# A change to a kernel

A Trainium2 kernel in Tile for eight cores. Each change is traced through the code before it is run; then its result is given, and at the end why.

## The inputs

From the reference program:

~~~python
kernel_name = 'mk_adaln_d1_jaxref_r4_254cea'
~~~

The reference program's inputs, by name, type and shape, before any split over the cores:

~~~text
L0_attn_x: bfloat16 [4, 2048, 256]
L0_attn_qkv_w: bfloat16 [256, 768]
L0_attn_qkv_b: bfloat16 [768]
L0_attn_out_w: bfloat16 [256, 256]
L0_attn_out_b: bfloat16 [256]
L0_ffn_gate_w: bfloat16 [16, 256]
L0_ffn_gate_bias: bfloat16 [16]
L0_ffn_w1: bfloat16 [16, 192, 256]
L0_ffn_w2: bfloat16 [16, 256, 192]
L0_ffn_w3: bfloat16 [16, 192, 256]
L0_ffn_ws1: bfloat16 [192, 256]
L0_ffn_ws2: bfloat16 [256, 192]
L0_ffn_ws3: bfloat16 [192, 256]
L0_c: bfloat16 [4, 256]
L0_wmod: bfloat16 [256, 1536]
~~~

## The kernel

This version passes the check below. Parts that the changes do not touch are left out, as marked.

~~~python
import numpy as np
import ml_dtypes
from concourse import mybir
import concourse.bass as bass
BF = mybir.dt.bfloat16
F16 = mybir.dt.float16
F32 = mybir.dt.float32
I32 = mybir.dt.int32
ACT = mybir.ActivationFunctionType
OP = mybir.AluOpType
AX = mybir.AxisListType
EN = mybir.EngineType
B, T, D = 4, 2048, 256
H, HD = 16, 16
E, I = 16, 192
NCH = 4
MT = 26
BLK = [(0, 2), (2, 2), (4, 2), (6, 1), (7, 1)]
def input_shard_spec():
    ab = ("core_a", "core_b")
    return {"L0_attn_x": (ab, None, None), "L0_c": (ab, None)}
def _tables():
    bf = ml_dtypes.bfloat16
    inv = 1.0 / 10000.0 ** (np.arange(0, HD, 2, dtype=np.float32) / HD)
    fr = np.arange(T, dtype=np.float32)[:, None] * inv[None, :].astype(np.float32)
    rope = np.concatenate([np.sin(fr), np.cos(fr)], -1).astype(np.float32)
    S = rope[:, 0::2].T
    C = rope[:, 1::2].T
# ... lines 29 to 32 left out
    for par in range(2):
# ... lines 34 to 36 left out
        tab[par, :, 0] = np.tile(C16[:, perm], (8, 1))
        tab[par, :, 1] = np.tile(S16[:, perm], (8, 1))
        key = np.arange(128)
        for hf in range(2):
            q = 32 * hf + np.arange(32)
            hide = np.where(key[None, :] < 64, key[None, :] > q[:, None], par == 0)
            mask[par, :, hf, :] = np.tile(-1e30 * hide, (4, 1))
    p = np.arange(128)
# ... lines 45 to 48 left out
    misc[:, 136:168] = np.tile(np.eye(32), (4, 1))
    misc[:, :128] = np.eye(128)
    misc[:, 128:136] = (p[:, None] // 16) == np.arange(8)[None, :]
    sel = np.zeros((16, 24, 128), np.float32)
    for m in range(24):
        for half in range(2):
            e = (128 * m + 64 * half) // I
            sel[e, m, 64 * half : 64 * half + 64] = 1.0
    return sel.astype(bf), tab.astype(np.float16), mask.astype(bf), cols, misc.astype(bf), np.eye(128, dtype=np.float32)
def kernel(tc, ins, outs):
    nc = tc.nc
# ... lines 60 to 68 left out
    idx16 = np.zeros((128, 2, 16), np.int32)
    idx16[:] = 15 - np.arange(16)[None, None, :]
    idx4 = np.zeros((128, 8), np.int32)
    idx4[:] = 3 - (np.arange(8) % 4)[None, :]
    idx_d = nc.inline_tensor(np.concatenate([idx16.reshape(128, 32), idx4], 1), name="idxtab")
    comb_d = [nc.dram_tensor(f"comb_dram{c}", [E, 128 * nq], BF) for c, (_, nq) in enumerate(BLK)]
    from contextlib import ExitStack
    with ExitStack() as st:
# ... lines 77 to 84 left out
        pools = [st_pool.enter_context(tc.psum_pool(name="ps_s", bufs=1))]
        st.callback(lambda: st_pool.close())
        flip = [0]
        def gu(shape, dt, name):
            flip[0] ^= 1
            return ps_g.tile(shape, dt, name=name, tag="AB"[flip[0]])
        def gu_fixed(shape, dt, name, tag):
            return ps_g.tile(shape, dt, name=name, tag=tag)
# ... lines 93 to 95 left out
        def raw(shape, name, dt=BF):
            return rp.tile(shape, dt, name=name, tag="raw")
# ... lines 98 to 101 left out
        c_col = const.tile([128, 2], BF, name="c_col")
        nc.scalar.dma_start(out=c_col[:], in_=ins["L0_c"][0, :].rearrange("(k p) -> p k", p=128))
        wqkv = [raw([128, 768], f"wqkv{k}") for k in range(2)]
        wmod = const.tile([128, 2, 1536], BF, name="wmod")
        wmv = ins["L0_wmod"][:, :].rearrange("(k p) n -> p k n", p=128)
        rtab = const.tile([128, 2, T], F16, name="rtab")
# ... lines 108 to 116 left out
        miscs = const.tile([128, 168], BF, name="miscs")
# ... lines 118 to 121 left out
        colc = const.tile([128, 4], F32, name="colc")
        nc.gpsimd.dma_start(out=colc[:], in_=cols_d[:, :])
        maskt = const.tile([128, 2, 128], BF, name="maskt")
        xo = const.tile([128, 8, D], BF, name="xo")
        xo_v = x[:, :, :].rearrange("b (cq tt two i) d -> (b two) tt i cq d", two=2, i=64, tt=2)
        wo_raw = const.tile([128, 2, D], BF, name="wo_raw")
        obrow = const.tile([1, D], BF, name="obrow")
        gw_raw = const.tile([16, D], BF, name="gw_raw")
        gb16 = const.tile([128, E], BF, name="gb16")
        id32 = const.tile([128, 128], F32, name="id32")
        idxt = const.tile([128, 40], I32, name="idxt")
# ... lines 133 to 148 left out
        KT = const.tile([128, 2, T], F16, name="KT")
        QE = const.tile([128, 2, 1024], F16, name="QE")
        QO = const.tile([128, 2, 1024], F16, name="QO")
        pz = const.tile([128, 4, 512], BF, name="pz")
        nc.gpsimd.memset(pz[:], 0.0)
        V = const.tile([128, 16, H, 17], BF, name="V")
        w1T = const.tile([128, 2, MT * 128], BF, name="w1T")
        w3T = const.tile([128, 2, MT * 128], BF, name="w3T")
        w2T = const.tile([128, MT, D], BF, name="w2T")
        ones1 = const.tile([1, 128], BF, name="ones1")
        nc.vector.memset(ones1[:], 1.0)
        onec = const.tile([128, 1], BF, name="onec")
        nc.vector.memset(onec[:], 1.0)
        warm = const.tile([128, 512], BF, name="warm")
        nc.vector.memset(warm[:], 0.0)
        id16 = const.tile([128, 128], F16, name="id16")
        ones16 = const.tile([1, 128], F16, name="ones16")
        nc.vector.memset(ones16[:], 1.0)
        mhalf = const.tile([128, 16], F32, name="mhalf")
        nc.gpsimd.memset(mhalf[:], -0.5)
        nc.gpsimd.memset(V[:, :, :, 16:17], 1.0)
        wps = ps_y.tile([128, 512], F32, name="wps", tag="y")
        for _ in range(12):
            nc.tensor.matmul(wps[:], lhsT=warm[:, 0:128], rhs=warm[:], start=True, stop=True)
        ctan = const.tile([128, 2], F32, name="ctan")
        nc.scalar.activation(ctan[:], c_col[:], ACT.Tanh, scale=0.5)
        csil = const.tile([128, 2], BF, name="csil")
        chalf = const.tile([128, 2], F32, name="chalf")
        nc.vector.tensor_scalar(out=chalf[:], in0=c_col[:], scalar1=0.5, scalar2=None, op0=OP.mult)
        nc.vector.scalar_tensor_tensor(out=csil[:], in0=ctan[:], scalar=1.0, in1=chalf[:], op0=OP.add, op1=OP.mult)
        nc.vector.tensor_copy(out=id16[:], in_=identb)
        modc = const.tile([128, 12], F32, name="modc")
        opc = const.tile([128, 12], F32, name="opc")
        def mod_cols(j0, j1):
            mps = gu([128, j1 - j0], F32, "mps")
            for j in range(j0, j1):
                for k in range(2):
                    nc.tensor.matmul(mps[:, j - j0 : j - j0 + 1], lhsT=wmod[:, k, 128 * j : 128 * j + 128], rhs=csil[:, k : k + 1], start=(k == 0), stop=(k == 1))
            nc.vector.tensor_copy(out=modc[:, j0:j1], in_=mps[:])
            nc.vector.tensor_scalar(out=opc[:, j0:j1], in0=modc[:, j0:j1], scalar1=1.0, scalar2=None, op0=OP.add)
        mod_cols(0, 4)
        sab = const.tile([128, 2], BF, name="sab")
        nc.vector.tensor_copy(out=sab[:], in_=modc[:, 0:2])
        opn = const.tile([128, 2], F32, name="opn")
        nc.vector.tensor_scalar(out=opn[:], in0=opc[:, 2:4], scalar1=-1.0, scalar2=None, op0=OP.mult)
        Ws = const.tile([128, 2, 4, 256], F16, name="Ws")
        Wv = const.tile([128, 2, 256], F16, name="Wv")
        bcol = const.tile([128, 8], F32, name="bcol")
        bvb = const.tile([128, 2], F16, name="bvb")
        def perm_views(dst, src):
            d = dst.rearrange("p (qk ab) n -> p qk ab n", qk=2)
            sv = src.rearrange("p (h j two) -> p h two j", j=8, two=2)
            da = [d[:, qk, 0, :].rearrange("p (h two j) -> p h two j", two=2, j=8) for qk in range(2)]
            db = [d[:, qk, 1, :].rearrange("p (h two j) -> p h two j", two=2, j=8) for qk in range(2)]
            return sv, da, db
        def scale_w(k):
            sv, da, db = perm_views(Ws[:, k], wqkv[k][:, 0:512])
            sc, scn = opc[:, 2 + k : 3 + k], opn[:, k : k + 1]
            for qk in (1, 0):
                h = slice(16 * qk, 16 * qk + 16)
                if k == 0:
                    nc.vector.tensor_scalar(out=da[qk], in0=sv[:, h], scalar1=sc, scalar2=None, op0=OP.mult)
                    nc.vector.tensor_scalar(out=db[qk][:, :, 0, :], in0=sv[:, h, 1, :], scalar1=scn, scalar2=None, op0=OP.mult)
                    nc.vector.tensor_scalar(out=db[qk][:, :, 1, :], in0=sv[:, h, 0, :], scalar1=sc, scalar2=None, op0=OP.mult)
                else:
                    nc.scalar.mul(da[qk], sv[:, h], sc)
                    nc.scalar.mul(db[qk][:, :, 0, :], sv[:, h, 1, :], scn)
                    nc.scalar.mul(db[qk][:, :, 1, :], sv[:, h, 0, :], sc)
        def bias_rows():
            br5 = raw([1, 5, 256], "br5", F16)
            brs, bvr = br5[:, 0:4, :], br5[:, 4, :]
            for n0, n1 in ((0, 512), (512, 768)):
                br = gu([1, n1 - n0], F32, "br")
                for k in range(2):
                    nc.tensor.matmul(br[:], lhsT=sab[:, k : k + 1], rhs=wqkv[k][:, n0:n1], start=(k == 0), stop=False)
                nc.tensor.matmul(br[:], lhsT=ones1[:, 0:1], rhs=brow[:, n0:n1], start=False, stop=True)
                if n0 == 0:
                    sv, da, db = perm_views(brs, br[:])
                    for qk in range(2):
# ... lines 228 to 230 left out
                        nc.scalar.copy(db[qk][:, :, 1, :], sv[:, h, 0, :])
                else:
                    nc.scalar.copy(bvr, br[:])
            yield
            bps = gu([128, 10], F32, "bps")
            for j in range(10):
                src = brs[:, j // 2, 128 * (j % 2) : 128 * (j % 2) + 128] if j < 8 else bvr[:, 128 * (j - 8) : 128 * (j - 8) + 128]
                nc.tensor.matmul(bps[:, j : j + 1], lhsT=src, rhs=ones16[:, 0:1], start=True, stop=True)
            nc.vector.tensor_copy(out=bcol[:], in_=bps[:, 0:8])
            nc.vector.tensor_copy(out=bvb[:], in_=bps[:, 8:10])
        eps5 = 1e-5
        def proj(c):
# ... lines 243 to 245 left out
            xn = wk.tile([128, 4, D], F16, name="xn")
            mv = wk.tile([128, 4, 2], F32, name="mv")
            ve = wk.tile([128, 4], F32, name="ve")
            rs = wk.tile([128, 4], F32, name="rs")
            for hf in range(2):
                for t in range(2 * hf, 2 * hf + 2):
                    s6 = wk.tile([128, 6], F32, name="s6")
                    nc.vector.bn_stats(out=s6[:], in_=xt[c][:, t, :])
                    nc.vector.bn_aggr(out=mv[:, t, :], in_=s6[:])
                hs = slice(2 * hf, 2 * hf + 2)
                nc.vector.tensor_scalar(out=ve[:, hs], in0=mv[:, hs, 1], scalar1=eps5, scalar2=None, op0=OP.add)
                nc.gpsimd.tensor_tensor(out=rs[:, hs], in0=ve[:, hs], in1=mhalf[:, 0:2], op=OP.pow)
            yield
# ... lines 259 to 262 left out
            xnT = wk.tile([128, 2, 4, 128], F16, name="xnT")
            for hf in range(2):
                tp = gu([128, 2, 2, 128], F16, "tp")
                for t in range(2):
                    for k in range(2):
                        nc.tensor.transpose(tp[:, k, t, :], xn[:, 2 * hf + t, 128 * k : 128 * k + 128], id16[:])
                if hf == 1 and early:
                    nc.scalar.copy(xnT[:, :, 2:4, :], tp[:])
                else:
                    nc.vector.tensor_copy(out=xnT[:, :, 2 * hf : 2 * hf + 2, :], in_=tp[:])
            yield
            rto = rtab[:, :, cs].rearrange("p s (t f) -> p s t f", t=4)
            def q_part(g):
# ... lines 276 to 279 left out
                ta = wk.tile([128, 2, 256], F16, name="ta_q")
# ... lines 281 to 284 left out
                qs = wk.tile([128, 256], F16, name="qs")
                nc.vector.tensor_tensor(out=qs[:], in0=ta[:, 0], in1=ta[:, 1], op=OP.add)
                eng.tensor_scalar(out=QE[:, g, 256 * c : 256 * c + 256], in0=qs[:], scalar1=colc[:, 0:1], scalar2=None, op0=OP.mult)
                if early and g == 0:
                    qs0.append(qs)
                else:
                    eng.tensor_scalar(out=QO[:, g, 256 * c : 256 * c + 256], in0=qs[:], scalar1=colc[:, 1:2], scalar2=None, op0=OP.mult)
            def k_part(g):
                ta = wk.tile([128, 2, 512], F16, name="ta_k")
                for ab in range(2):
                    if ab and not early:
                        yield
                    k1 = gu([128, 512], F32, "k1")
# ... lines 298 to 301 left out
                nc.vector.tensor_tensor(out=KT[:, g, cs], in0=ta[:, 0], in1=ta[:, 1], op=OP.add)
                if False:
                    yield
            def v_part(t2):
                vp = gu([128, 2, 256], F32, "vp")
                for t in range(2):
                    for k in range(2):
                        nc.tensor.matmul(vp[:, t], lhsT=xnT[:, k, 2 * t2 + t, :], rhs=Wv[:, k, :], start=(k == 0), stop=(k == 1))
                t0 = 4 * c + 2 * t2
                nc.scalar.copy(V[:, t0 : t0 + 2, :, 0:16], vp[:].rearrange("p t (h d) -> p t h d", h=H))
# ... lines 312 to 315 left out
            if early:
                nc.vector.tensor_scalar(out=QO[:, 0, 0:256], in0=qs0[0][:], scalar1=colc[:, 1:2], scalar2=None, op0=OP.mult)
            v_part(0)
            yield
# ... lines 320 to 325 left out
        gab = const.tile([128, 2, D], F32, name="gab")
        Wo = const.tile([128, 2, D], F16, name="Wo")
        obg = const.tile([1, D], F16, name="obg")
        gwT = const.tile([128, 2, E], F32, name="gwT")
        wo16 = const.tile([128, 2, D], F16, name="wo16")
        csb = const.tile([128, 2, 128], BF, name="csb")
        def wprep_small():
            mod_cols(6, 10)
            nc.vector.tensor_copy(out=csb[:], in_=csil[:].unsqueeze(2).broadcast_to([128, 2, 128]))
            nc.gpsimd.tensor_copy(out=wo16[:], in_=wo_raw[:])
            yield
            gp = gu([128, 2, D], F32, "gp")
            for j, off in ((0, 512), (1, 1280)):
                for k in range(2):
                    nc.tensor.matmul(gp[:, j], lhsT=csb[:, k, :], rhs=wmod[:, k, off : off + 256], start=(k == 0), stop=(k == 1))
            sg = wk.tile([128, 2, D], F32, name="sg", tag="h2", bufs=1)
            ag = wk.tile([128, 2, D], F32, name="ag", tag="h2f", bufs=1)
            nc.vector.tensor_scalar(out=sg[:], in0=gp[:], scalar1=0.0, scalar2=2.0, op0=OP.is_ge, op1=OP.mult)
            nc.vector.tensor_scalar(out=sg[:], in0=sg[:], scalar1=-1.0, scalar2=None, op0=OP.add)
            nc.vector.tensor_tensor(out=ag[:], in0=sg[:], in1=gp[:], op=OP.mult)
            nc.vector.scalar_tensor_tensor(out=gab[:], in0=ag[:], scalar=0.25, in1=sg[:], op0=OP.max, op1=OP.mult)
            nc.vector.tensor_tensor(out=Wo[:], in0=wo_raw[:], in1=gab[:, 0:1, :].broadcast_to([128, 2, D]), op=OP.mult)
            yield
            op = gu([1, D], F32, "op")
            for k in range(2):
                nc.tensor.matmul(op[:], lhsT=bvb[:, k : k + 1], rhs=wo16[:, k, :], start=(k == 0), stop=False)
            nc.tensor.matmul(op[:], lhsT=ones1[:, 0:1], rhs=obrow[:], start=False, stop=True)
            nc.vector.tensor_tensor(out=obg[:], in0=op[:], in1=gab[0:1, 0, :], op=OP.mult)
            gt = gu([128, 2, E], BF, "gt")
            for k in range(2):
                nc.tensor.transpose(gt[:, k, :], gw_raw[:, 128 * k : 128 * k + 128], miscs[0:16, 0:16])
            nc.vector.tensor_copy(out=gwT[:], in_=gt[:])
            yield
        groups = [(0, 6), (6, 6), (12, 6), (18, 6), (24, 2)]
        def load_transposed():
            for dst, w, ws in ((w1T, "L0_ffn_w1", "L0_ffn_ws1"), (w3T, "L0_ffn_w3", "L0_ffn_ws3")):
                nc.gpsimd.memset(dst[:, :, 24 * 128 + I :], 0.0)
                nc.gpsimd.tensor_copy(out=dst[:, :, 0:3072:1536], in_=KT[:, :, 1022:1024])
                nc.gpsimd.tensor_copy(out=dst[:, :, 3072:3073], in_=KT[:, :, 1023:1024])
                nc.sync.dma_start_transpose(out=dst[:, :, 24 * 128 : 24 * 128 + I], in_=ins[ws][:, :])
                nc.sync.dma_start_transpose(out=dst[:, :, 0 : 24 * 128], in_=ins[w][:, :, :].flatten_outer_dims())
        def late_w():
            load_transposed()
            yield
        def load_cols(m0, n, name):
            r = raw([128, 2, 768], name)
            if m0 < 24:
                e0 = m0 * 128 // I
                for k in range(2):
                    nc.sync.dma_start(
                        out=r[:, k, :].rearrange("p (e i) -> p e i", i=I),
                        in_=ins["L0_ffn_w2"][e0 : e0 + 4, 128 * k : 128 * k + 128, :].rearrange("e p i -> p e i"))
            else:
                nc.gpsimd.memset(r[:, :, I:256], 0.0)
                for k in range(2):
                    nc.sync.dma_start(out=r[:, k, 0:I], in_=ins["L0_ffn_ws2"][128 * k : 128 * k + 128, :])
            return r
        def wprep():
            def load(m0, n):
                return load_cols(m0, n, "r2")
            nxt = load(*groups[0])
            yield
            for gi, (m0, n) in enumerate(groups):
                r2 = nxt
                if gi + 1 < len(groups):
                    nxt = load(*groups[gi + 1])
                for h in range(0, n, 3):
                    hn = min(3, n - h)
                    tp = gu([128, 3, 2, 128], BF, "tp")
                    for i in range(hn):
                        for k in range(2):
                            nc.tensor.transpose(tp[:, i, k, :], r2[:, k, 128 * (h + i) : 128 * (h + i) + 128], identb)
                    src = tp[:, 0:hn].rearrange("p i k f -> p i (k f)")
                    if m0 < 24:
                        nc.vector.tensor_tensor(out=w2T[:, m0 + h : m0 + h + hn, :], in0=src, in1=gab[:, 1:2, :].broadcast_to([128, hn, D]), op=OP.mult)
                    else:
                        nc.vector.scalar_tensor_tensor(out=w2T[:, m0 + h : m0 + h + hn, :], in0=src, scalar=0.5, in1=gab[:, 1:2, :].broadcast_to([128, hn, D]), op0=OP.mult, op1=OP.mult)
                    yield
        attn_t = {}
        def attn_units(c):
            b0, nq = BLK[c]
            t0 = 2 * b0
            keyed_ops = []
            if nq == 2:
                for kt in range(0, t0, 2):
                    keyed_ops.append(dict(
                        segs=[(kt, 0, 0, 256), (kt + 1, 256, 0, 256)], masks=(), exps=[(0, 512, 0)], pad=False,
                        av=[(kt + j, qb, 256 * j + 128 * qb) for j in range(2) for qb in range(2)]))
                keyed_ops.append(dict(
                    segs=[(t0, 0, 0, 256), (t0 + 2, 256, 128, 128)], masks=(0, 256), exps=[(0, 384, 0)], pad=False,
                    av=[(t0, 0, 0), (t0, 1, 128), (t0 + 2, 1, 256)]))
                keyed_ops.append(dict(
                    segs=[(t0 + 1, 0, 64, 192), (t0 + 3, 192, 192, 64)], masks=(0, 192), exps=[(0, 192, 64), (192, 256, 320)], pad=True,
                    av=[(t0 + 1, 0, 0), (t0 + 1, 1, 128), (t0 + 3, 1, 256)]))
            else:
                for kt in range(0, t0 - 3, 4):
                    keyed_ops.append(dict(
                        segs=[(kt + j, 128 * j, 0, 128) for j in range(4)], masks=(), exps=[(0, 512, 0)], pad=False,
                        av=[(kt + j, 0, 128 * j) for j in range(4)]))
                rest = t0 % 4
                lead = [(t0 - rest + j, 256 - 128 * rest + 128 * j, 0, 128) for j in range(rest)]
                lo = 256 - 128 * rest
                keyed_ops.append(dict(
                    segs=lead + [(t0, 256, 0, 128), (t0 + 1, 448, 64, 64)], masks=(256, 448), exps=[(lo, 384, lo), (448, 512, 448)], pad=True,
                    av=[(t, 0, o) for t, o, _, _ in lead] + [(t0, 0, 256), (t0 + 1, 0, 384)]))
            units = []
            for g in range(2):
                for par_h, QX in ((0, QE), (1, QO)):
                    hs = [(r, 2 * r + par_h) for r in range(4)]
                    for i, k in enumerate(keyed_ops):
                        units.append(dict(k, g=g, QX=QX, hs=hs, first=par_h == 0 and i == 0, last=par_h == 1 and i == len(keyed_ops) - 1))
            return units
        def emit_S(c, u):
            g, QX, hs = u["g"], u["QX"], u["hs"]
            s = pools[0].tile([128, 4, 512], F32, name="st", tag="st")
            q0 = 128 * BLK[c][0]
            for si, (k, o, q, n) in enumerate(u["segs"]):
                for i, (r, _) in enumerate(hs):
                    nc.tensor.matmul(
                        s[:, i, o : o + n], lhsT=KT[32 * r : 32 * r + 32, g, 128 * k : 128 * k + 128],
                        rhs=QX[32 * r : 32 * r + 32, g, q0 + q : q0 + q + n], start=(not u["masks"] or si == 0), stop=True, skip_group_check=True)
            for o in u["masks"]:
                for hf in range(2):
                    for i, (r, _) in enumerate(hs):
                        rr = slice(32 * r, 32 * r + 32)
                        nc.tensor.matmul(s[:, i, o + 32 * hf : o + 32 * hf + 32], lhsT=maskt[rr, hf, :], rhs=miscs[rr, 136:168], start=False, stop=True, skip_group_check=True)
            return s
        def emit_exp(c, u, s):
            p = pz if u["pad"] else pp.tile([128, 4, 512], BF, name="pt", tag="pt")
            for lo, hi, o in u["exps"]:
                nc.scalar.activation(p[:, :, o : o + hi - lo], s[:, :, lo:hi], ACT.Exp, scale=0.25)
            return p
        acc_t = {}
        slow_mode = []
        okt = const.tile([128, 2 * len(BLK), 2, 16], BF, name="okt")
        nc.gpsimd.memset(okt[:], 1.0)
        def emit_AV(c, u, p):
            g, hs, first, last, ops = u["g"], u["hs"], u["first"], u["last"], u["av"]
            nq = BLK[c][1]
            if first:
                acc_t[0] = ps_a.tile([128, 512], F32, name="acc", tag="acc")[:, 0 : 136 * nq].rearrange("p (q h d) -> p q h d", q=nq, h=8)
            acc = acc_t[0]
            nops = len(ops) * 4
            n = 0
            for i, (_, hh) in enumerate(hs):
                for t, qb, o in ops:
                    nc.tensor.matmul(
                        acc[:, qb, hh, :], lhsT=p[:, i, o : o + 128], rhs=V[:, t, 8 * g + hh, :],
                        start=(first and n == 0), stop=(last and n == nops - 1), skip_group_check=True)
                    n += 1
            if last:
                if g == 0:
                    attn_t[c] = wk.tile([128, 2, D], F16, name="attn")
                rec = wk.tile([128, nq, 8], F32, name="rec", tag="rec")
                nc.vector.reciprocal(out=rec[:], in_=acc[:, :, :, 16])
                rr = rec[:].rearrange("p q h -> p (q h)")
                if not slow_mode:
                    nc.gpsimd.tensor_scalar(out=okt[:, 2 * c + g, 0, 0 : 8 * nq], in0=rr, scalar1=1e-26, scalar2=None, op0=OP.is_ge)
                    nc.gpsimd.tensor_scalar(out=okt[:, 2 * c + g, 1, 0 : 8 * nq], in0=rr, scalar1=1e20, scalar2=None, op0=OP.is_le)
                nc.vector.tensor_tensor(
                    out=attn_t[c][:, 0:nq, 128 * g : 128 * g + 128].rearrange("p q (h d) -> p q h d", h=8), in0=acc[:, :, :, 0:16],
                    in1=rec[:].unsqueeze(3).broadcast_to([128, nq, 8, 16]), op=OP.mult)
        x1_t, h2T_t, cb_t, cT_t = {}, {}, {}, {}
        mt = lambda name, shape=[128, 32], dt=F32: wk.tile(shape, dt, name=name)
        def post(c):
# ... lines 491 to 493 left out
            aT = wk.tile([128, 2, 2, 128], F16, name="aT")
# ... lines 495 to 501 left out
            for qb in range(nq):
                for k in range(2):
                    nc.tensor.matmul(pj[:, qb], lhsT=aT[:, k, qb, :], rhs=Wo[:, k, :], start=(k == 0), stop=False)
                nc.tensor.matmul(pj[:, qb], lhsT=ones16[:], rhs=obg[:], start=False, stop=True)
            x1 = wk.tile([128, 2, D], F32, name="x1", bufs=3)
            x1_t[c] = x1
# ... lines 508 to 513 left out
            ve = mt("ve2", [128, nq])
            nc.vector.tensor_scalar(out=ve[:], in0=mv[:, :, 1], scalar1=eps5, scalar2=None, op0=OP.add)
            rs = mt("rs2", [128, nq])
            nc.gpsimd.tensor_tensor(out=rs[:], in0=ve[:], in1=mhalf[:, 0:nq], op=OP.pow)
            yield
            h2 = wk.tile([128, 2, D], F32, name="h2", bufs=1)
# ... lines 520 to 526 left out
            h2f = wk.tile([128, 2, 256], F32, name="h2f", bufs=1)
            h2T = wk.tile([128, 2, 256], BF, name="h2T", bufs=3)
# ... lines 529 to 546 left out
            def keyed(src, n, bits, code, name):
                k1 = mt(name + "k1", [128, n], I32)
                v.tensor_scalar(out=k1[:], in0=src.bitcast(I32), scalar1=31, scalar2=bits, op0=OP.arith_shift_right, op1=OP.bitwise_and)
                v.tensor_tensor(out=k1[:], in0=k1[:], in1=code, op=OP.bitwise_xor)
                k2 = mt(name + "k2", [128, n], I32)
                v.tensor_scalar(out=k2[:], in0=src.bitcast(I32), scalar1=-1 - bits, scalar2=None, op0=OP.bitwise_and)
                k3 = mt(name + "k3", [128, n], I32)
                v.tensor_tensor(out=k3[:], in0=k2[:], in1=k1[:], op=OP.bitwise_or)
                return k3[:].bitcast(F32)
            sbp = sb[:].rearrange("p g (a b) -> p g a b", b=2)
            mx = mt("mx", [128, ng, 2])
            sm = mt("sm", [128, ng, 2])
            v.tensor_tensor(out=mx[:], in0=sbp[:, :, :, 0], in1=sbp[:, :, :, 1], op=OP.max)
            v.tensor_tensor(out=sm[:], in0=sbp[:, :, :, 0], in1=sbp[:, :, :, 1], op=OP.add)
            t1 = mt("t1", [128, ng])
            t2 = mt("t2", [128, ng])
            gs = mt("gs", [128, ng])
            v.tensor_tensor(out=t1[:], in0=mx[:, :, 0], in1=mx[:, :, 1], op=OP.add)
            v.tensor_tensor(out=t2[:], in0=sm[:, :, 0], in1=sm[:, :, 1], op=OP.max)
            v.tensor_tensor(out=gs[:], in0=t1[:], in1=t2[:], op=OP.max)
            gk = keyed(gs[:], ng, 3, idxt[:, 32 : 32 + ng], "g").rearrange("p (q a b) -> p q a b", q=nq, a=2)
            gmx = mt("gmx", [128, nq, 2])
            gmn = mt("gmn", [128, nq, 2])
            v.tensor_tensor(out=gmx[:], in0=gk[:, :, :, 0], in1=gk[:, :, :, 1], op=OP.max)
            v.tensor_tensor(out=gmn[:], in0=gk[:, :, :, 0], in1=gk[:, :, :, 1], op=OP.min)
            u1 = mt("u1", [128, nq])
            u2 = mt("u2", [128, nq])
            v.tensor_tensor(out=u1[:], in0=gmx[:, :, 0], in1=gmx[:, :, 1], op=OP.min)
            v.tensor_tensor(out=u2[:], in0=gmn[:, :, 0], in1=gmn[:, :, 1], op=OP.max)
            sec = mt("sec", [128, nq])
            v.tensor_tensor(out=sec[:], in0=u1[:], in1=u2[:], op=OP.max)
            em = mt("em", [128, ng])
            v.tensor_tensor(out=em[:].rearrange("p (q a) -> p q a", q=nq), in0=gk.rearrange("p q a b -> p q (a b)"), in1=sec[:].unsqueeze(2).broadcast_to([128, nq, 4]), op=OP.is_ge)
# ... lines 580 to 588 left out
            for qb in range(nq):
                v.max(out=m8[:, qb, :], in_=mmq[:, qb, :])
            sl = mt("sl", [128, nq, E])
            v.tensor_tensor(out=sl[:], in0=mmq, in1=m8[:, :, 3:4].broadcast_to([128, nq, E]), op=OP.is_ge)
            v.tensor_tensor(out=sl[:], in0=sl[:], in1=sc[:], op=OP.mult)
            ws = mt("wsum", [128, nq])
            v.tensor_reduce(out=ws[:], in_=sl[:], axis=AX.X, op=OP.add)
            v.tensor_scalar(out=ws[:], in0=ws[:], scalar1=1e-20, scalar2=None, op0=OP.add)
            wr = mt("wr", [128, nq])
            v.reciprocal(out=wr[:], in_=ws[:])
            cm = wk.tile([128, 2, E], BF, name="cm")
# ... lines 600 to 605 left out
            cT = wk.tile([16, 256], BF, name="cT")
            nc.vector.tensor_copy(out=cT[:, 0 : 128 * nq].rearrange("p (q f) -> p q f", q=nq), in_=ct[:, 0:nq])
            cT_t[c] = cT
            if c < len(BLK) - 1:
                w = 128 * nq
                nc.sync.dma_start(out=comb_d[c][:, :], in_=cT[:, 0:w])
# ... lines 612 to 614 left out
                for j0 in range(0, 8, nj):
                    cb = raw([128, 3 * nj, w], "cb")
                    cb_t[c].append(cb)
                    cbv = cb[:].rearrange("p (j m) f -> p m j f", m=3)
                    js = slice(j0, j0 + nj)
# ... lines 620 to 625 left out
        def load_sel():
            selt[:] = [raw([16, 12, 128], f"sel{k}") for k in range(2)]
            for k in range(2):
                nc.sync.dma_start(out=selt[k][:], in_=sel_d[:, 12 * k : 12 * k + 12, :])
        def safe_attention(c, M):
            attn_t[c] = wk.tile([128, 2, D], F16, name="attn")
            b0, nq = BLK[c]
            for qb in range(nq):
                a = 2 * (b0 + qb)
                nk = a + 2
                for h in range(H):
                    g, hh = h // 8, h % 8
                    rr = slice(32 * (hh // 2), 32 * (hh // 2) + 32)
                    QX = (QE, QO)[hh % 2]
                    s = pools[0].tile([128, 4, 512], F32, name="st", tag="st")
                    sf = s[:].rearrange("p b f -> p (b f)")[:, 0 : 128 * nk]
                    for k0 in range(0, nk, 4):
                        k1 = min(k0 + 4, nk)
                        last = k1 == nk
                        nc.tensor.matmul(
                            sf[:, 128 * k0 : 128 * k1], lhsT=QX[rr, g, 128 * (b0 + qb) : 128 * (b0 + qb) + 128], rhs=KT[rr, g, 128 * k0 : 128 * k1],
                            start=True, stop=not last, skip_group_check=True)
                        if last:
                            nc.tensor.matmul(sf[:, 128 * a : 128 * a + 256], lhsT=identb, rhs=M[:], start=False, stop=True, skip_group_check=True)
                    mx = wk.tile([128, 1], F32, name="smx")
                    nc.vector.tensor_reduce(out=mx[:], in_=sf, axis=AX.X, op=OP.max)
                    nm = wk.tile([128, 1], F32, name="snm")
                    nc.vector.tensor_scalar(out=nm[:], in0=mx[:], scalar1=-0.25, scalar2=None, op0=OP.mult)
                    p = pp.tile([128, 4, 512], BF, name="pt", tag="pt")
                    pf = p[:].rearrange("p b f -> p (b f)")[:, 0 : 128 * nk]
                    nc.scalar.activation(pf, sf, ACT.Exp, bias=nm[:], scale=0.25)
                    acc = ps_a.tile([128, 512], F32, name="acc", tag="acc")[:, 0:272].rearrange("p (q h d) -> p q h d", q=2, h=8)
                    for k0 in range(0, nk, 2):
# ... lines 659 to 661 left out
                        pT = wk.tile([128, 2, 128], BF, name="spT")
# ... lines 663 to 665 left out
                    rec = wk.tile([128, 1], F32, name="srec")
                    nc.vector.reciprocal(out=rec[:], in_=acc[:, 0, 0, 16:17])
                    nc.vector.tensor_scalar(out=attn_t[c][:, qb, 16 * h : 16 * h + 16], in0=acc[:, 0, 0, 0:16], scalar1=rec[:], scalar2=None, op0=OP.mult)
        def safe_path():
            slow_mode.append(1)
            M = wk.tile([128, 256], BF, name="smask", bufs=1)
            nc.vector.memset(M[0:64, 128:256], -1e30)
            nc.vector.memset(M[64:128, 0:128], 0.0)
            for t in range(2):
                for hf in range(2):
                    q0 = 64 * t + 32 * hf
                    nc.sync.dma_start(out=M[q0 : q0 + 32, 128 * t : 128 * t + 128], in_=mask_d[:, :, :, :][bass.ds(par, 1), 0:32, hf, :])
            for c in range(len(BLK)):
                safe_attention(c, M)
                drain([post(c)])
                if c == len(BLK) - 1:
                    load_sel()
                drain([moe(c, c == len(BLK) - 1)])
        def flush():
            while pend:
                pend.pop(0)()
        pairs = []
        def moe(c, tail=False):
            h2T = h2T_t[c]
            y = None
            HM, H3, CB = {}, {}, {}
            b0, nq = BLK[c]
            mq, w = 4 // nq, 128 * nq
            order = [(24, 2)] + [(m, mq) for m in range(0, 24, mq)]
            NQ = len(order)
            per = 6 * mq // 2
            sh = [128, mq, w]
            D0 = 5 if tail else 1
            nh = ny = n = 0
            bank = [0]
            def combine(k, eng):
                m = order[k][0]
                h3 = wk.tile(sh, BF, name="hc", tag="hc", bufs=4)
                H3[k] = h3
                cbs = CB.pop(k)[:] if tail else cb_t[c][m // per][:, m % per : m % per + mq, :]
                eng.tensor_tensor(out=h3[:], in0=HM.pop(k)[:], in1=cbs, op=OP.mult)
            while ny < NQ:
                flush()
                done_h = nh
                if n >= D0:
                    for i in range(2 if tail else 1):
                        if nh < NQ and nh <= n - 1 and (not tail or nh in CB or nh in H3):
                            k = nh
                            if k not in H3:
                                combine(k, nc.vector if i == 1 or (tail and n >= NQ) else nc.gpsimd)
                            nh += 1
                if n < NQ:
# ... lines 718 to 720 left out
                    else:
                        A = gu_fixed(sh, F32, "ga", "A")[:]
# ... lines 723 to 729 left out
                    if silu:
                        t = wk.tile(sh, BF, name="sm", tag="am", bufs=2)
                        nc.scalar.activation(t[:, 0:cnt], A, ACT.Silu)
                    else:
                        t = wk.tile(sh, F32, name="tm", tag="tm", bufs=2)
                        nc.scalar.activation(t[:, 0:cnt], A, ACT.Tanh, scale=0.5)
                    def finish(n=n, m=m, cnt=cnt, A=A, Bk=Bk, t=t, silu=silu):
                        if not silu:
                            a = wk.tile(sh, BF, name="am", tag="am", bufs=2)
                            nc.vector.scalar_tensor_tensor(out=a[:, 0:cnt], in0=t[:, 0:cnt], scalar=1.0, in1=A, op0=OP.add, op1=OP.mult)
                        if m < 24:
                            hh = HM[n] = wk.tile(sh, BF, name="hm", tag="hm", bufs=8)
                        else:
                            hh = H3[n] = wk.tile(sh, BF, name="hs", tag="hs", bufs=1)
                        if silu:
                            nc.vector.scalar_tensor_tensor(out=hh[:, 0:cnt], in0=t[:, 0:cnt], scalar=2.0, in1=Bk, op0=OP.mult, op1=OP.mult)
                        else:
                            nc.vector.tensor_tensor(out=hh[:, 0:cnt], in0=a[:, 0:cnt], in1=Bk, op=OP.mult)
                    pend.append(finish)
                while ny < NQ and (ny < done_h if n < NQ + 1 else ny < nh):
                    m, cnt = order[ny]
                    if y is None:
                        y = ps_y.tile([128, 2, D], F32, name="y", tag="y")
                    h3 = H3.pop(ny)
                    for i in range(cnt):
                        for qb in range(nq):
                            nc.tensor.matmul(y[:, qb], lhsT=h3[:, i, 128 * qb : 128 * qb + 128], rhs=w2T[:, m + i, :],
                                             start=(ny == 0 and i == 0 and qb == 0), stop=(ny == NQ - 1 and i == cnt - 1 and qb == nq - 1), skip_group_check=True)
                    ny += 1
                n += 1
                if tail and n >= D0:
                    for k in range(nh, min(nh + 2, n, NQ)):
                        if k in H3:
                            continue
                        m = order[k][0]
                        bank[0] = (bank[0] + 1) % 3
                        cp = ps_a.tile(sh, F32, name="cp", tag="acc") if bank[0] == 0 else gu_fixed(sh, F32, "cpg", "xAB"[bank[0]])
                        for j in range(mq):
                            nc.tensor.matmul(cp[:, j], lhsT=selt[(m + j) // 12][:, (m + j) % 12, :], rhs=cT_t[c][:, 0:w], start=True, stop=True)
                        CB[k] = wk.tile(sh, BF, name="cbt", tag="cbt", bufs=4)
                        nc.scalar.copy(CB[k][:], cp[:])
                yield
            n0 = nq * D
            send_ok = c == len(BLK) - 2 and not slow_mode
            W = n0 + 2 if send_ok else n0
            minew = wk.tile([128, 2 * D], BF, name="mine", bufs=2)
            everyw = wk.tile([128, 8, 2 * D], BF, name="every", bufs=1)
            mine, every = minew[:, 0:W], everyw[:, :, 0:W]
            if send_ok:
                nc.vector.tensor_reduce(out=minew[:, n0 : n0 + 1], in_=okt[:].rearrange("p a b f -> p (a b f)"), axis=AX.X, op=OP.min)
                nc.vector.memset(minew[:, n0 + 1 : W], 0.0)
            nc.vector.tensor_tensor(out=minew[:, 0:n0].rearrange("p (q f) -> p q f", q=nq), in0=y[:, 0:nq], in1=x1_t[c][:, 0:nq], op=OP.add)
            with tc.collective(replica_groups=[list(range(8))], shared_outs=[every], sems=1) as cc:
                inc = cc.remote_dma_broadcast_einops(every, mine, remote_sem=cc.sems[0], repeat="R p f -> S p R f")
                cc.wait_inc(cc.sems[0], inc, acquire=[every])
            if send_ok:
                okr = const.tile([128, 1], BF, name="okr")
                nc.vector.tensor_reduce(out=okr[:], in_=everyw[:, :, n0], axis=AX.X, op=OP.min)
                guard.append(okr)
            ov = out[:, :, :].rearrange("b (cq tt two i) d -> two tt i b cq d", two=2, i=64, tt=2)
            ev = everyw[:, :, 0:n0].rearrange("p (b two) (q d) -> p two b q d", two=2, q=nq)
            for tt in range(2):
                for pr in range(2):
                    eng = nc.sync if not tail or pr == 0 else nc.scalar
                    for q in range(nq):
                        eng.dma_start(out=ov[pr, tt, :, :, b0 + q, :], in_=ev[64 * tt : 64 * tt + 64, pr, :, q, :])
            yield
        def drain(gens):
            for g in gens:
                for _ in g:
                    pass
        def chain(gens):
            for g in gens:
                yield from g
        class Stream:
            def __init__(self, gens, start, end, steps):
                self.g, self.start, self.end, self.steps, self.done = chain(gens), start, end, steps, 0
            def run(self, i):
                if i < self.start:
                    return
                if self.end >= 10**9:
                    want = self.rate * (i + 1 - self.start)
                else:
                    want = self.steps if i + 1 >= self.end else self.steps * (i + 1 - self.start) / (self.end - self.start)
                while self.done < want:
                    self.done += 1
                    next(self.g, None)
                if i + 1 >= self.end:
                    for _ in self.g:
                        pass
        p0 = proj(0)
        next(p0)
        scale_w(1)
        br = bias_rows()
        next(br)
        next(p0)
        scale_w(0)
        late_loads()
        next(p0)
        next(br, None)
        next(p0)
        next(p0)
        for k in range(2):
            nc.scalar.mul(Wv[:, k], wqkv[k][:, 512:768], opc[:, 2 + k : 3 + k])
        prologue.close()
        units = []
        base = []
        for c in range(len(BLK)):
            base.append(len(units))
            units += [(c, u) for u in attn_units(c)]
        n = len(units)
        NP, NM = 12, 15
        streams = [
            Stream([p0], 0, 3, 5),
            Stream([proj(1), wprep_small()], 0, base[1] - 1, NP + 4),
            Stream([proj(2)], base[1] - 1, base[1] + 14, NP),
            Stream([late_w()], base[1] - 1, base[1], 1),
            Stream([wprep()], base[1] - 3, base[1] + 9, 10),
            Stream([post(0)], base[1] + 1, base[1] + 10, 9),
            Stream([proj(3)], base[2], base[2] + 18, NP),
            Stream([post(1)], base[2] + 1, base[2] + 11, 9),
            Stream([post(2)], base[3] + 1, base[3] + 10, 9),
            Stream([post(3)], base[4] + 1, base[4] + 11, 9),
            Stream([moe(0)], base[1] + 10, base[2] + 10, NM),
            Stream([moe(1)], base[2] + 11, base[3] + 9, NM),
            Stream([moe(2)], base[3] + 10, base[4] + 9, NM),
        ]
        LEFT = 6
        m2 = moe(3)
        m2s = Stream([m2], base[4] + 12, n, 9 - LEFT)
        m2s.end = 10**9
        m2s.rate = (9 - LEFT) / (n - base[4] - 12)
        with tc.manual_schedule(engines={EN.PE}):
            S = emit_S(0, units[0][1])
            for i in range(n):
                c, u = units[i]
                P = emit_exp(c, u, S)
                flush()
                for st_ in streams + [m2s]:
                    st_.run(i)
                if i + 1 < n:
                    S = emit_S(*units[i + 1])
                emit_AV(c, u, P)
            st_pool.close()
            pt = st_pool.enter_context(tc.psum_pool(name="ps_t", bufs=1, reuse_waits="tile"))
            turn = [0, 2]
            def tail_pair(shape):
                j = turn[0]
                turn[0] = (j + 1) % turn[1]
                if j == 2:
                    return gu_fixed(shape, F32, "ga", "A")[:], gu_fixed(shape, F32, "ub", "B")[:]
                return pt.tile(shape, F32, name="tg", tag=f"g{j}")[:], pt.tile(shape, F32, name="tu", tag=f"u{j}")[:]
            load_sel()
            flush()
            pairs.append(tail_pair)
            p3 = post(4)
            def go(g, n=1):
                for _ in range(n):
                    flush()
                    next(g, None)
            go(p3, 3)
            go(m2, 2)
            go(p3)
            go(m2)
            go(p3)
            go(m2)
            m3 = moe(4, True)
            go(p3, 2)
            go(m2, 1)
            go(m3, 1)
            drain([m2])
            go(m3, 2)
            go(m3, 1)
            idle = ps_a.tile([128, 512], F32, name="idle", tag="acc")
            for _ in range(5):
                nc.tensor.matmul(idle[:], lhsT=warm[:, 0:128], rhs=warm[:], start=True, stop=True)
            go(p3)
            drain([p3])
            drain([m3])
            cnt = ps_a.tile([1, 1], F32, name="cnt", tag="acc")
            nc.tensor.matmul(cnt[:], lhsT=guard[0][:], rhs=onec[:], start=True, stop=True)
        flag = const.tile([1, 1], I32, name="flag")
        nc.vector.tensor_scalar(out=flag[:], in0=cnt[:], scalar1=127.5, scalar2=None, op0=OP.is_lt)
        unsafe = nc.values_load(flag[0:1, 0:1], min_val=0, max_val=1)
        st_pool.close()
# ... lines 915 to 919 left out
~~~

## The check

Each version is built for the chip and then run in the instruction-level simulator with its race detector on. The run must end, and the outputs must be finite and agree with the reference within bounds. A version can fail by a data race, a semaphore race, a deadlock, NaN or inf, wrong values, a read of memory that it has not written, or a refusal by the build. The simulator fills memory that was never written with NaN and refuses most reads of bytes that still belong to an earlier tile. Tile gives a tile its slot at its first write; tiles of one tag take their slots in the order in which the code first writes them, while other ready work may be reordered; a deadlock over slots is found when the kernel is built. The race detector takes semaphore waits and drains, with what follows from them, as order. Queue order serves between TensorE's matmuls and transposes, except in the row-tile case below; on another engine it does not order a compute instruction's write after an earlier compute instruction's read, whatever the distance. It also counts as data races, when nothing orders them, two engines on one PSUM bank and 32-partition quadrant, reads included; two matmuls from different row tiles of one tiling mode into one bank and quadrant; and two Pool instructions in which different Q7 cores both read or both write the same 16 partitions, the cores being counted from each operand's start partition. A wait on an engine's compute instruction covers its earlier compute instructions. Most reads of SBUF or PSUM bytes last written under another tensor's name are refused, padding included.

## Change 1, to the kernel above

~~~diff
--- before.py
+++ after.py
@@ -801,22 +801,40 @@
         def chain(gens):
             for g in gens:
                 yield from g
+        PROJ = [0.2, 0.2, 0.8, 0.6, 0.6, 0.8, 0.6, 0.6, 0.6, 0.6, 0.8, 0.1]
+        POST = [0.4, 1.0, 0.2, 0.9, 1.1, 0.1, 0.2, 0.5, 0.1]
         class Stream:
-            def __init__(self, gens, start, end, steps):
-                self.g, self.start, self.end, self.steps, self.done = chain(gens), start, end, steps, 0
-            def run(self, i):
-                if i < self.start:
-                    return
-                if self.end >= 10**9:
-                    want = self.rate * (i + 1 - self.start)
-                else:
-                    want = self.steps if i + 1 >= self.end else self.steps * (i + 1 - self.start) / (self.end - self.start)
-                while self.done < want:
-                    self.done += 1
-                    next(self.g, None)
-                if i + 1 >= self.end:
+            def __init__(self, gens, start, end, costs, late=False):
+                self.g, self.start, self.end, self.costs, self.late = chain(gens), start, end, list(costs), late
+                self.credit = 0.0
+            def step(self):
+                self.costs.pop(0)
+                self.credit -= 1.0
+                next(self.g, None)
+                if not self.costs:
                     for _ in self.g:
                         pass
+        def run_period(i, budget):
+            todo = []
+            for st_ in streams:
+                if i < st_.start or not st_.costs:
+                    continue
+                left = max(1, st_.end - i)
+                st_.need = len(st_.costs) / left
+                st_.credit += st_.need
+                todo.append(st_)
+            used = 0.0
+            plan = []
+            for st_ in sorted(todo, key=lambda q: -q.credit):
+                k = 0
+                forced = i + 1 >= st_.end
+                while k < len(st_.costs) and (forced or (st_.credit - k >= 0.999 and (used == 0.0 or used + st_.costs[k] <= budget))):
+                    used += st_.costs[k]
+                    k += 1
+                plan.append((st_.late, streams.index(st_), k, st_))
+            for _, _, k, st_ in sorted(plan, key=lambda q: q[:2]):
+                for _ in range(k):
+                    st_.step()
         p0 = proj(0)
         next(p0)
         scale_w(1)
@@ -838,35 +856,34 @@
             base.append(len(units))
             units += [(c, u) for u in attn_units(c)]
         n = len(units)
-        NP, NM = 12, 15
+        LEFT = 6
+        MOE = [1.6] * 13 + [0.5, 0.4]
+        m2 = moe(3)
         streams = [
-            Stream([p0], 0, 3, 5),
-            Stream([proj(1), wprep_small()], 0, base[1] - 1, NP + 4),
-            Stream([proj(2)], base[1] - 1, base[1] + 14, NP),
-            Stream([late_w()], base[1] - 1, base[1], 1),
-            Stream([wprep()], base[1] - 3, base[1] + 9, 10),
-            Stream([post(0)], base[1] + 1, base[1] + 10, 9),
-            Stream([proj(3)], base[2], base[2] + 18, NP),
-            Stream([post(1)], base[2] + 1, base[2] + 11, 9),
-            Stream([post(2)], base[3] + 1, base[3] + 10, 9),
-            Stream([post(3)], base[4] + 1, base[4] + 11, 9),
-            Stream([moe(0)], base[1] + 10, base[2] + 10, NM),
-            Stream([moe(1)], base[2] + 11, base[3] + 9, NM),
-            Stream([moe(2)], base[3] + 10, base[4] + 9, NM),
+            Stream([proj(1)], 0, base[1] - 1, PROJ),
+            Stream([wprep_small()], base[1] - 4, base[1] + 1, [0.5, 0.8, 0.5]),
+            Stream([proj(2)], base[1] - 1, base[2] - 2, PROJ),
+            Stream([late_w()], base[1] - 1, base[1], [0.0]),
+            Stream([wprep()], base[1] + 1, base[1] + 12, [0.0] + [0.8] * 9),
+            Stream([post(0)], base[1] + 1, base[1] + 11, POST),
+            Stream([proj(3)], base[2], base[3] - 3, PROJ),
+            Stream([post(1)], base[2] + 1, base[2] + 12, POST),
+            Stream([post(2)], base[3] + 1, base[3] + 11, POST),
+            Stream([post(3)], base[4] + 1, base[4] + 11, POST),
+            Stream([moe(0)], base[1] + 12, base[2] + 12, MOE, True),
+            Stream([moe(1)], base[2] + 12, base[3] + 11, MOE, True),
+            Stream([moe(2)], base[3] + 11, base[4] + 11, MOE, True),
+            Stream([m2], base[4] + 11, n + 9, [1.6] * 8, True),
         ]
-        LEFT = 6
-        m2 = moe(3)
-        m2s = Stream([m2], base[4] + 12, n, 9 - LEFT)
-        m2s.end = 10**9
-        m2s.rate = (9 - LEFT) / (n - base[4] - 12)
         with tc.manual_schedule(engines={EN.PE}):
             S = emit_S(0, units[0][1])
             for i in range(n):
                 c, u = units[i]
                 P = emit_exp(c, u, S)
                 flush()
-                for st_ in streams + [m2s]:
-                    st_.run(i)
+                for _ in range((2, 1, 2)[i] if i < 3 else 0):
+                    next(p0, None)
+                run_period(i, 0.35 + sum(hi - lo for lo, hi, _ in u["exps"]) * 0.0034)
                 if i + 1 < n:
                     S = emit_S(*units[i + 1])
                 emit_AV(c, u, P)
~~~

### Trace

1. The hunks in order.
 - Hunk 1 adds the cost lists `PROJ` (12 entries) and `POST` (9), rewrites `Stream` with `costs`, `late` and `credit`, and adds `run_period`. It touches no tile directly. It decides the order in which generators emit work on PSUM tags A/B and on the tags `raw`, `h2`, `h2f`, `hm` and others.
 - Hunk 2 changes the windows. `p0` leaves the list, `wprep_small` becomes its own stream, `wprep` starts at `base[1] + 1`, and `moe(3)` becomes an ordinary late stream.
 - The loop now advances `p0` by `(2, 1, 2)[i]` and calls `run_period`.

2. The window numbers. A two-tile block has t0/2 + 2 operations, times 4 units. Block 0 has 2·4 = 8, block 1 has 16, block 2 has 24. Blocks 3 and 4 have 3 + 1 = 4 operations each, so 16 units. Hence `base` = [0, 8, 24, 48, 64] and n = 80. The windows are:
 - proj(1) 0–7, wprep_small 4–9, proj(2) 7–22, late_w 7–8;
 - wprep 9–20, post(0) 9–19, proj(3) 24–45;
 - post(1) 25–36, post(2) 49–59, post(3) 65–75;
 - moe(0) 20–36, moe(1) 36–59, moe(2) 59–75, m2 75–89.

3. Does every stream finish in its window? `forced = i + 1 >= st_.end` lets k reach `len(st_.costs)` at i = end−1. The last `step` then drains through `for _ in self.g`. So a generator with more yields than costs still ends, and one with fewer is safe through `next(self.g, None)`. Only m2 has an end beyond 79.

4. `p0` is no longer drained. Is chunk 0 complete? Five `next(p0)` run before the loop and 2 + 1 + 2 run inside it, ten in all. The old stream also made five and then drained. proj is partly left out, so its yields cannot be counted in full. The lists agree, though: a non-early proj takes 12 steps, and the printed `if ab and not early: yield` in two `k_part` calls accounts for two of them, leaving ten for the early one.
 The dates also fit. At i = 0 two steps run before `emit_AV`, as before. The g = 1 part is first needed by `emit_S` for unit 4, emitted at i = 3, and the last `p0` step is at i = 2. The suspicion closes on the printed lines, with the left-out yields as a small remainder.

5. Are K, Q and V ready for the other blocks?
 - Unit 8 is scored at i = 7, and proj(1) is forced at i = 6.
 - Unit 24 is scored at i = 23, and proj(2) is forced at i = 21.
 - Unit 48 is scored at i = 47, and proj(3) is forced at i = 44.
 - `load_transposed` copies `KT[:, :, 1022:1024]`, chunk 1, at i = 7, one trip after proj(1) ended.
 All are written before they are read.

6. `wprep_small` is split off. It has three yields and is forced at i = 8. Its results `gab`, `Wo`, `obg` and `gwT` are read by wprep and post(0), both from i = 9. Its `sg` and `ag` hold the tags `h2` and `h2f` with `bufs=1`. Post takes those from i = 9, after the last `sg` reader was emitted. `bvb` and `csil` do not move.

7. The post-to-moe order. post(0) is forced at i = 18 and moe(0) starts at 20. post(1) is forced at 35 and moe(1) starts at 36. post(2) is forced at 58 and moe(2) starts at 59. post(3) is forced at 74 and m2 starts at 75. The `w2T` tiles end at i = 19, before moe(0). No two moe streams overlap: 36, 59 and 75 are exact hand-overs, so `hs` (`bufs=1`) and `every` are used by one at a time. A block's attention ends at i = 7, 23, 47 and 63, before its post starts.

8. A/B banks and `pend`. A moe step leaves `finish` pending, which still reads `A` and `Bk`. Could another stream write tag A or B first? The plan is sorted by `(late, index)`, so moe steps come last in a period. Further moe steps begin with `flush()`, and the next trip flushes before any stream runs. `emit_S` and `emit_AV` use the tags `st` and `acc`. Closed.

9. Tag `raw`: wprep's r2 tiles against post(0)'s four `cb` tiles. If `cb` were first written before the last r2, then r2 might wait on slots that only moe(0) frees. moe(0)'s matmuls come after r2's transposes on the fixed PE order, which would be a cycle if slots are few. The slot count is left out, so the order must be simulated.
 Budgets from i = 8 repeat 2.09, 2.09, 1.66, 1.22. The last r2 load is in wprep step 8 (one first load, then two steps each for groups 0 to 2, then the first step of group 3).
 - i = 9: wprep credit 0.909 and post 0.9, neither moves.
 - i = 10: wprep 1, post 1. i = 11: wprep 2 (0.8 leaves no room for post's 1.0).
 - i = 12: post 2 and 3. i = 13: wprep 3 and 4. i = 14: post 4.
 - i = 15: post 5 and 6 (1.1 + 0.1). i = 16: wprep 5 and 6, post 7.
 - i = 17: proj(2) takes 2.0, others wait.
 - i = 18: wprep 7 and 8 by credit, post 8 and 9 forced.
 Execution in trip 18 follows the list index: wprep is 4 and post(0) is 5. So the last r2 load precedes post steps 8 and 9. Which post step emits `cb` is left out. It follows the `ct` transposes and the printed `cT` copy near the end, and the 0.5 cost of step 8 after 0.1 and 0.2 suits them. The order stays r2 first, then `cb`, as in the passing code. Closed on that reading.

10. `cb` of the next block against moe of the present one. post(1) emits its `cb` by i = 35 and moe(0) finishes in trip 35 after it. The waiting party is a load of later data, and moe(0)'s remaining combines need no later raw tile. The old windows overlapped likewise: post(1) ran to 35 and moe(0) to 34. No cycle follows from the printed lines.

11. The m2 credits. i = 75: 0.571. i = 76: +0.615 = 1.187, one step. i = 77: 0.770. i = 78: 1.406, one step. i = 79: 0.406 + 0.6 = 1.006 ≥ 0.999, one step. Three steps, the same count as the old rate of 0.75 gave, so the tail's five `go(m2)` steps plus the drain meet the same positions. The last one falls at 79 instead of 78, so a `finish` is pending when `st_pool.close()` runs. Its tiles are in tags A and B of `ps_g`, not in the closed pool, and the printed `flush()` after `load_sel()` runs it before `go(p3, 3)`. Closed.

12. Python names. `run_period` reads `streams` from the enclosing function, bound before the first call. `streams.index(st_)` compares by identity. `LEFT` and `st_.need` are harmless. The late_w cost 0.0 adds nothing to `used`. Consuming `m2` directly after `chain` used it is legal, and `chain` is not resumed.

13. Weighing. No instruction is added or dropped; the emission order changes, and with it the A/B tag that `gu` gives some tiles. Tile derives the semaphores from that order. The riskiest place is the raw tag in trip 18, closed by `sorted(plan, key=lambda q: q[:2])`, which puts wprep before post(0). The next is the undrained `p0`, closed by the ten-step count. The forecast is that the version passes, with a slot deadlock as the main remaining doubt.

Verdict before the run: it passes the check (chance of passing: 85 in 100).

### Result

The version passed the check.

## Why change 1 passed

A near version read memory that it had not written, or went out of bounds:

~~~text
concourse.bass_interp.WorkerFailure: Worker process crashed during simulation: 1 (exit code 1), 2 (exit code 1), 3 (exit code 1), 4 (exit code 1), 5 (exit code 1), 6 (exit code 1), 7 (exit code 1), 8 (exit code 1)
Worker 1 raised RuntimeError: Attempt to read data for sbuf tensor V_159 (id: 30) accessed memory that's partially uninitialized
(The other workers' errors are in this exception's `raised`, and on stderr.)
~~~

From that version to this one:

~~~diff
--- before.py
+++ after.py
@@ -861,5 +861,4 @@
         m2 = moe(3)
         streams = [
-            Stream([p0], 0, 3, PROJ[-5:]),
             Stream([proj(1)], 0, base[1] - 1, PROJ),
             Stream([wprep_small()], base[1] - 4, base[1] + 1, [0.5, 0.8, 0.5]),
@@ -883,4 +882,6 @@
                 P = emit_exp(c, u, S)
                 flush()
+                for _ in range((2, 1, 2)[i] if i < 3 else 0):
+                    next(p0, None)
                 run_period(i, 0.35 + sum(hi - lo for lo, hi, _ in u["exps"]) * 0.0034)
                 if i + 1 < n:
~~~

The easiest break was starving `p0`, which fills `V` for tiles that unit 0 already reads. Its `av` list is `(t0, 0, 0), (t0, 1, 128), (t0 + 2, 1, 256)`, so at `t0` = 0 it needs `V` tiles 0 and 2 in trip 0. `next(p0, None)` in `(2, 1, 2)[i]` gives two steps there ahead of `emit_AV`. The old stream also gave two: `want` = 5/3.

The near version scheduled `Stream([p0], 0, 3, PROJ[-5:])` by credit. In trip 0 that credit is 5/3 = 1.667. One step costs 0.6, then `st_.credit - k` = 0.667 fails the 0.999 test, so only one step ran. The old code rounded 1.667 up; the credit test rounds it down.

`V` then had its ones column from `nc.gpsimd.memset(V[:, :, :, 16:17], 1.0)` but lacked data from `v_part`. The message fits that: it reports a read of `V_159` that is "partially uninitialized". It names no unit, but by the end of trips 0, 1 and 2 the near version had given `p0` 1, 3 and 5 steps and this one 2, 3 and 5, so `p0` lags only for the reads of unit 0. Which `v_part` call the second step makes is in the left-out lines. The rule comes from the check, by which a version can fail by a read of memory that it has not written; and Tile makes no later write to the same bytes precede a read already emitted.

On a chip. No chip run of this version is shown, and a pass in the simulator leaves that open.

The trace in hindsight. The forecast was right. Step 4 decided it: "At i = 0 two steps run before `emit_AV`, as before" is the fact the near run confirms, though the step never named `V` tiles 0 and 2. Step 9's trip-by-trip credits and step 11's m2 credits (0.571, 1.187, 0.770, 1.406, 1.006) recompute. Step 4's ten steps and step 9's place of the `cb` writes rested on left-out lines; the pass settles that these cause no failure in the simulator. Step 13 ranked the raw tag above `p0`, while the near failure was in `p0`.

To carry over. When a pacing rule for generator streams changes from rounding up to a credit threshold, count the steps each producer gets in its first trips and compare them with the tiles the first consumer reads.
